# A change to a kernel

A Trainium2 kernel in raw Bass for eight cores. Each change is traced through the code before it is run; then its result is given, and at the end why.

## The inputs

From the reference program:

~~~python
kernel_name = 'mk_sandwich_d1_jaxref_4096_d950ae'
def setup_inputs(seed: int = 0):
    np.random.seed(seed)
    _w = jnp.asarray
    def _L0_attn_setup():
        import jax, jax.numpy as jnp
        import numpy as np
        NUM_HEADS = 32
        NUM_KV_HEADS = 8
        HEAD_DIM = 128
        HIDDEN = 4096
        B, L = (2, 4096)
        def _phi(x):
            return jax.nn.elu(x) + 1.0
        key = jax.random.key(seed)
        ks = jax.random.split(key, 9)
        s = 1.0 / np.sqrt(HIDDEN)
        return {'hidden_states': jax.random.normal(ks[0], (B, L, HIDDEN), jnp.float32), 'Wq': jax.random.normal(ks[1], (HIDDEN, HIDDEN), jnp.float32) * s, 'bq': jnp.zeros((HIDDEN,), jnp.float32), 'Wk': jax.random.normal(ks[2], (NUM_KV_HEADS * HEAD_DIM, HIDDEN), jnp.float32) * s, 'bk': jnp.zeros((NUM_KV_HEADS * HEAD_DIM,), jnp.float32), 'Wv': jax.random.normal(ks[3], (NUM_KV_HEADS * HEAD_DIM, HIDDEN), jnp.float32) * s, 'bv': jnp.zeros((NUM_KV_HEADS * HEAD_DIM,), jnp.float32), 'Wo': jax.random.normal(ks[4], (HIDDEN, HIDDEN), jnp.float32) * s, 'bo': jnp.zeros((HIDDEN,), jnp.float32)}
    _L0_attn_in = _L0_attn_setup()
    def _L0_ffn_setup():
        import jax, jax.numpy as jnp
        import numpy as np
        _TRIPLES = [(1, 2, 3), (1, 4, 5), (1, 7, 6), (2, 4, 6), (2, 5, 7), (3, 4, 7), (3, 6, 5)]
        def _oct_struct():
            S = np.zeros((8, 8, 8), np.float32)
            S[0, 0, 0] = 1.0
            for i in range(1, 8):
                S[0, i, i] = 1.0
                S[i, 0, i] = 1.0
                S[i, i, 0] = -1.0
            for a, b, c in _TRIPLES:
                for x, y, z in ((a, b, c), (b, c, a), (c, a, b)):
                    S[x, y, z] = 1.0
                    S[y, x, z] = -1.0
            return jnp.asarray(S)
        S_OCT = _oct_struct()
        N_EMBD = 4096
        HIDDEN = 10928
        def ternary_dequant(W):
            scale = jnp.mean(jnp.abs(W))
            Wq = scale * jnp.clip(jnp.round(W / scale), -1.0, 1.0)
            return W + jax.lax.stop_gradient(Wq - W)
        def oct_ternary_linear(xp, W):
            Wq = ternary_dequant(W)
            M = jnp.einsum('jik,jod->koid', S_OCT, Wq)
            return jnp.einsum('...id,koid->...ko', xp, M)
        key = jax.random.key(seed)
        k1, k2, k3, k4 = jax.random.split(key, 4)
        B, T = (2, 2048)
        d8, h8 = (N_EMBD // 8, HIDDEN // 8)
        std_in = 1.0 / np.sqrt(N_EMBD)
        std_h = 1.0 / np.sqrt(HIDDEN)
        return {'x': jax.random.normal(k1, (B, T, N_EMBD), jnp.float32), 'w_gate': jax.random.normal(k2, (8, h8, d8), jnp.float32) * std_in, 'w_up': jax.random.normal(k3, (8, h8, d8), jnp.float32) * std_in, 'w_down': jax.random.normal(k4, (8, d8, h8), jnp.float32) * std_h}
    _L0_ffn_in = _L0_ffn_setup()
    _d = {
        "L0_attn_hidden_states": _L0_attn_in["hidden_states"],
        "L0_attn_Wq": _L0_attn_in["Wq"],
        "L0_attn_bq": _L0_attn_in["bq"],
        "L0_attn_Wk": _L0_attn_in["Wk"],
        "L0_attn_bk": _L0_attn_in["bk"],
        "L0_attn_Wv": _L0_attn_in["Wv"],
        "L0_attn_bv": _L0_attn_in["bv"],
        "L0_attn_Wo": _L0_attn_in["Wo"],
        "L0_attn_bo": _L0_attn_in["bo"],
        "L0_ffn_w_gate": _L0_ffn_in["w_gate"],
        "L0_ffn_w_up": _L0_ffn_in["w_up"],
        "L0_ffn_w_down": _L0_ffn_in["w_down"],
    }
    _x0 = _d["L0_attn_hidden_states"]
    _d["L0_attn_hidden_states"] = jax.random.normal(jax.random.fold_in(jax.random.key(seed), 1), (4, 2048, 4096), dtype=_x0.dtype)
    del _x0
    return _d
~~~

## The kernel

This version passes the check below. Parts that the changes do not touch are left out, as marked.

~~~python
import contextlib
import numpy as np
import concourse.bass as bass
import concourse.mybir as mybir
from concourse.bass_utils import run_bass_kernel_spmd
F32 = mybir.dt.float32
I32 = mybir.dt.int32
BF16 = mybir.dt.bfloat16
AF = mybir.ActivationFunctionType
ALU = mybir.AluOpType
AX = mybir.AxisListType
SEQ, OWN, D, DKV = (2048, 1024, 4096, 1024)
H8, D8 = (1366, 512)
NOC = 11
# ... lines 15 to 22 left out
NU = 768
def _oct_singles():
    TR = [(1, 2, 3), (1, 4, 5), (1, 7, 6), (2, 4, 6), (2, 5, 7), (3, 4, 7), (3, 6, 5)]
    S = np.zeros((8, 8, 8), int)
    S[0, 0, 0] = 1
    for i in range(1, 8):
        S[0, i, i] = 1
        S[i, 0, i] = 1
        S[i, i, 0] = -1
    for a, b, c in TR:
        for x, y, z in ((a, b, c), (b, c, a), (c, a, b)):
            S[x, y, z] = 1
            S[y, x, z] = -1
    out = [[] for _ in range(8)]
    for k in range(8):
        sk = -1 if k == 0 else 1
        for j in range(8):
            for i in range(8):
                if S[j, i, k] != 0 and S[j, i, k] * sk < 0:
                    out[k].append((i, j))
    return out
SINGLES = _oct_singles()
assert [len(s) for s in SINGLES] == [1, 3, 3, 3, 3, 3, 3, 3]
def _kv_steps():
    out = []
    nw = 0
    for g in range(4):
# ... lines 50 to 67 stand in the diff
                nw += 1
        assert len(kinds) <= len(secs)
        out += [(s, k[0], k[1], k[2]) for s, k in zip(secs, kinds)]
    assert nw == 132
    return out
KVSTEP = _kv_steps()
KV_AT = {s[0]: b for b, s in enumerate(KVSTEP)}
STAT_SEC = {g: max(s[0] for s in KVSTEP if s[1] == 'S' and s[2] == g) + 1 for g in (1, 2, 3)}
STAT_AT = {v: g for g, v in STAT_SEC.items()}
def _prep_secs():
    ok = [u for u in range(262, 640) if not (u > 390 and u <= 513 and u % 16 in (0, 1, 15))]
    return [ok[i * len(ok) // 132] for i in range(132)]
PSEC = _prep_secs()
# ... lines 81 to 87 stand in the diff
    gu = {}
    for n in range(4 * LN_SLOTS):
# ... lines 90 to 95 stand in the diff
    seq = []
    for r in range(8):
        seq.append(('H', r, r))
        seq += plain[2 * r:2 * r + 2]
    seq.append((0, 0, 0))
    seq += plain[16:]
    assert len(seq) == 30
# ... lines 103 to 105 left out
DH = []
for _k, _i, _j in DSEQ:
    _w = _j if _k == 'H' else 8 + _j
    _h = _i if _k == 'H' else 8 + _i
    if _w not in DW:
# ... lines 111 to 116 stand in the diff
    return p[1] if p[0] == 'H' else 8 + p[1]
DW_LAST = {w: max(n for n, p in enumerate(DSEQ) if _w_of(p) == w) for w in DW}
DH_LAST = {h: max(n for n, p in enumerate(DSEQ) if _h_of(p) == h) for h in DH}
DK_FIRST = {k: min(n for n, p in enumerate(DSEQ) if p[0] == k) for k in range(8)}
DK_LAST = {k: max(n for n, p in enumerate(DSEQ) if p[0] == k) for k in range(8)}
DH_POS = {r: DSEQ.index(('H', r, r)) for r in range(8)}
def build_program():
# ... lines 124 to 144 left out
    wt_d = dint('wt', [2, NOC, 128, 4, 16, 128], BF16)
    dwt_d = dint('dwt', [16, 128, NOC, 512], BF16)
    hb_d = dint('hb', [8, 16, 128, NOC, 256], BF16)
    def sb(name, shape, dt, kb):
        return nc.alloc_sbuf_tensor_at(name, shape, dt, offset=SB0 + int(kb * KB))
# ... lines 150 to 152 left out
    ST = sb('ST', [128, 16, 1024], F32, 64)
    RAW = sb('RAW', [128, 4, 1024], F32, 128)
    WH = sb('WH', [128, 5, 1024], BF16, 144)
    WL = sb('WL', [128, 5, 1024], BF16, 154)
    BG = sb('BG', [128, 3, 1024], F32, 164)
# ... lines 158 to 164 stand in the diff
    VTH = sb('VTH', [128, 2, 4, 129], BF16, 198)
    VTL = sb('VTL', [128, 2, 4, 129], BF16, 200.0625)
    PR = sb('PR', [128, 2, 1024], F32, 164)
    PX = sb('PX', [128, 2, 16, 128], BF16, 172)
# ... lines 169 to 184 left out
    WT = sb('WT', [128, 2, 4, 16, 128], BF16, 112)
# ... lines 186 to 200 left out
    SM = sb('SM', [128, 160], F32, 205.625)
    bq_c = SM[:, 0:32]
    bq1_c = SM[:, 32:64]
    MVs = SM[:, 64:72].rearrange('p (t c) -> p t c', c=2)
# ... lines 205 to 212 left out
    SCP = SM[:, 108:111]
    SCN = SM[:, 112:115]
    NMR = SM[:, 116:117]
    C2 = SM[:, 117:118]
# ... lines 217 to 223 stand in the diff
    cst_in = sem('cst_in')
    x_in = [sem(f'x_in{i}') for i in range(16)]
    XT0, HP0 = 32, 96
    raw_in = [sem(f'raw_in{i}') for i in range(4)]
# ... lines 228 to 239 left out
    wt_in = [sem(f'wt_in{i}') for i in range(2)]
# ... lines 241 to 246 left out
    w_hi, w_lo, w_mm, blk_mm = sem('w_hi'), sem('w_lo'), sem('w_mm'), sem('blk_mm')
    bn, aggr, rsq, dg, mr_mm, mr_cp = sem('bn'), sem('aggr'), sem('rsq'), sem('dg'), sem('mr_mm'), sem('mr_cp')
    c_sub, c_mul, c_hi, c_lo = sem('c_sub'), sem('c_mul'), sem('c_hi'), sem('c_lo')
    absum, abtot, th_mm, thc = sem('absum'), sem('abtot'), sem('th_mm'), sem('thc')
    z_add, k_min, k_exp, k_phi, k_hi, k_lo, v_hi, v_lo = (sem('z_add'), sem('k_min'), sem('k_exp'), sem('k_phi'),
                                                         sem('k_hi'), sem('k_lo'), sem('v_hi'), sem('v_lo'))
# ... lines 253 to 260 left out
    fill_mm, had_ev, wht, pl_add, silu, hmul = sem('fill_mm'), sem('had_ev'), sem('wht'), sem('pl_add'), sem('silu'), sem('hmul')
# ... lines 262 to 271 left out
    def bg_done(b):
        _, kind, g, i = KVSTEP[b]
        if kind == 'S':
            return bn, 32 * g + 2 * i + 2
        if kind == 'W':
# ... lines 277 to 290 left out
    def sp_raw(e, u):
        if u >= 4:
            e.wait_ge(w_lo, u - 3)
        e.dma_start(out=RAW[:, u % 4], in_=wsrc(u)).then_inc(raw_in[u % 4], 16)
    def sp_bg(e, b):
        sec, kind, g, i = KVSTEP[b]
# ... lines 297 to 299 left out
        if kind == 'S':
            row = (1024, 1536, 512, 0)[g] + (i // 4) * 128
            src = x_d[row:row + 128, (i % 4) * 1024:(i % 4 + 1) * 1024]
        elif kind == 'C':
# ... lines 304 to 306 left out
        e.dma_start(out=BG[:, b % 3], in_=src).then_inc(bg_in[b % 3], 16)
# ... lines 308 to 337 left out
    def sp_attn(e):
        e.dma_start(out=IDN[:], in_=id_d).then_inc(cst_in, 16)
        e.dma_start(out=bq_c, in_=bq_d).then_inc(cst_in, 16)
        for i in range(16):
            row = 1024 + (i // 4) * 128
            e.dma_start(out=ST[:, i], in_=x_d[row:row + 128, (i % 4) * 1024:(i % 4 + 1) * 1024]).then_inc(x_in[i], 16)
        for u in range(4):
            sp_raw(e, u)
        for j in range(16):
            e.wait_ge(bn, 2 * j + 2)
            e.dma_start(out=ST[:, j], in_=xf_d[0, j]).then_inc(x_in[j], 16)
        for u in range(4, 7):
            sp_raw(e, u)
        for u in range(NU):
            if u + 7 < NU:
                sp_raw(e, u + 7)
            if u < 256 and u % 16 == 3:
                blk = u // 16
                if blk >= 1:
                    e.wait_ge(z_add, 4 * blk)
                e.dma_start(out=BB[:], in_=bkv_d[blk % 4]).then_inc(bb_in, 16)
            if u + 2 in KV_AT:
                sp_bg(e, KV_AT[u + 2])
# ... lines 361 to 376 left out
            if u - 1 in PREP_AT:
                i = PREP_AT[u - 1]
                e.wait_ge(p_w, 6 * i + 6)
                if i < 88:
                    oc, lay, dcc = i // 8, (i // 4) % 2, i % 4
                    e.dma_start(out=wt_d[lay, oc, :, dcc], in_=PX[:, i % 2]).then_inc(px_out[i % 2], 16)
                else:
                    hc, q = divmod(i - 88, 4)
# ... lines 385 to 408 left out
            if u == 700:
                for i in range(2):
                    e.wait_ge(px_out[i], 16 * 66)
                e.dma_start(out=WT[:, 0], in_=wt_d[0, 0]).then_inc(wt_in[0], 16)
# ... lines 413 to 427 stand in the diff
            if n % 22 == 21 and q < 3 and 1 <= f <= 4:
                if f == 1:
                    e.wait_ge(xo_out, 16 * 8 * (q + 2))
                e.wait_ge(fill_mm, F)
                sp_xt(e, q + 1, 2 * f - 2)
# ... lines 433 to 442 stand in the diff
                sp_h_out(e, n // 2 - 1)
            if F - 2 in LN_GU:
                tau, slot = LN_GU[F - 2]
                sp_ln(e, tau, slot, False)
                if slot >= 12 and slot % 4 == 0:
# ... lines 448 to 455 stand in the diff
        for tt in range(2):
            e.dma_start(out=hb_d[2 * q + tt].rearrange('v p o x -> p v o x')[:, :, oc, :],
                        in_=GH[:, :, tt].rearrange('p v h t -> p v (h t)')).then_inc(h_out, 16)
    def sp_dw(e, t, l):
        n = t * 16 + l
        if n >= 4:
            tp, lp = divmod(n - 4, 16)
            e.wait_ge(dn_mm, 30 * tp + DW_LAST[DW[lp]] + 1)
        e.dma_start(out=DWR[:, n % 4], in_=dwt_d[DW[l]]).then_inc(dw_in[n % 4], 16)
    def sp_dh(e, t, h):
        e.wait_ge(h_out, 32 * NOC * (t // 2 + 1))
        if h < 8:
            n = t * 8 + h
            if n >= 2:
                tp, r = divmod(n - 2, 8)
                e.wait_ge(dn_mm, 30 * tp + DH_LAST[r] + 1)
            e.dma_start(out=HR[:, n % 2], in_=hb_d[t, h].rearrange('p o (h t) -> p o h t', h=2)).then_inc(hr_in[n % 2], 16)
        else:
            i = h - 8
            if t >= 2:
                e.wait_ge(dn_mm, 30 * (t - 2) + DH_LAST[h] + 1)
            e.dma_start(out=hp(t % 2, i), in_=hb_d[t, h].rearrange('p o (h t) -> p o h t', h=2)).then_inc(x_in[t % 2 * 8 + i], 16)
    def sp_x_out(e, t):
        e.wait_ge(d_x, 4 * t + 4)
        e.dma_start(out=out_d[t * 128:t * 128 + 128, :], in_=DX[:]).then_inc(out_out, 16)
# ... lines 481 to 487 stand in the diff
                h, w = _h_of(p), _w_of(p)
                if (t, h) not in seen_h:
                    seen_h.add((t, h))
                    sp_dh(e, t, h)
                if (t, w) not in seen_w:
                    seen_w.add((t, w))
# ... lines 494 to 508 left out
    def act_hi(e, u):
        e.wait_ge(raw_in[u % 4], 16 * (u // 4 + 1))
        if u >= 5:
            e.wait_ge(w_mm, u - 4)
        e.activation(out=WH[:, u % 5], in_=RAW[:, u % 4], func=AF.Copy).then_inc(w_hi, 1)
    def act_c_hi(e, g, j, src):
        n = 16 * g + j
        e.wait_ge(c_mul, n + 1)
        if g == 1:
            e.wait_ge(c_lo, 16)
        if g >= 2:
            e.wait_ge(w_mm, 64 * (g - 1))
        if g == 3 and j == 0:
            e.wait_ge(w_mm, 128)
        e.activation(out=A[g % 2][:, 2 * j:2 * j + 2, 0, :], in_=src.rearrange('p (c t) -> p c t', c=2), func=AF.Copy).then_inc(c_hi, 1)
    def act_mr(e, g, i):
        e.wait_ge(mr_mm, 2 * g + i + 1)
        if g >= 1:
            e.wait_ge(c_lo, 16 * g)
        e.activation(out=MR[:, i], in_=PS[:, 7], func=AF.Copy).then_inc(mr_cp, 1)
    def act_kv_evict(e, blk):
        if blk % 2 == 0:
            for t in range(4):
                n = blk // 2 * 4 + t
                e.wait_ge(k_min, n + 1)
                e.activation(out=P1[:], in_=P1[:], func=AF.Exp).then_inc(k_exp, 1)
# ... lines 535 to 541 stand in the diff
    def act_v_hi(e, blk, t):
        n = blk // 2 * 4 + t
        e.wait_ge(z_add, blk * 4 + t + 1)
        if n >= 2:
# ... lines 546 to 552 stand in the diff
            src = LO if slot == 2 else LX
            e.wait_ge(ln_nm, k + 1)
            for c in range(4):
                e.activation(out=LO[:, c * 1024:c * 1024 + 1024], in_=src[:, c * 1024:c * 1024 + 1024], func=AF.Identity,
                             bias=NMR, scale=RY[:, 0:1]).then_inc(ln_ap, 1)
        if slot >= 9 and slot % 4 == 1:
            m = 4 * tau + (slot - 9) // 4
            for b in range(2):
# ... lines 561 to 563 left out
                e.activation(out=SG[:, 4 * b:4 * b + 4], in_=PS[:, b].rearrange('p (i t) -> p i t', i=4), func=AF.Copy).then_inc(ln_sg, 1)
            e.wait_ge(ln_sg, 2 * m + 2)
            e.wait_ge(xo_out, 16 * m)
            e.activation(out=XO[:, 8:16, 0, :], in_=SG[:], func=AF.Copy, scale=-16.0).then_inc(ln_ph, 1)
        if slot >= 12 and slot % 4 == 0:
            m = 4 * tau + (slot - 12) // 4
            e.wait_ge(ln_w, 6 * m + 6)
            e.activation(out=XO[:, 0:8, 0, :], in_=SG2[:], func=AF.Copy).then_inc(ln_hh, 1)
# ... lines 572 to 587 stand in the diff
                act_v_hi(e, u // 16 - 1, 2)
                act_v_hi(e, u // 16 - 1, 3)
            if u - 2 in STAT_AT:
# ... lines 591 to 599 stand in the diff
                    e.activation(out=KVH[:, 3 * b:3 * b + nh], in_=PS[:, 4 + b, 0:nh * 129].rearrange('p (h v) -> p h v', h=nh)[:, :, 0:128],
                                 func=AF.Copy).then_inc(kvt_hi, 1)
            if q_head(u, 0):
                s, m = q_head(u, 0)
# ... lines 604 to 611 left out
                e.activation(out=QH[:, n % 2], in_=QP3[:], func=AF.Copy).then_inc(q_hi, 1)
            if q_head(u, 3):
# ... lines 614 to 618 left out
                    e.wait_ge(xs_out, 256)
                    e.wait_ge(w_mm, 256)
                e.activation(out=A0[:, m, 0, :], in_=PS[:, 2 + n % 2], func=AF.Copy, scale=RC[:, m // 4:m // 4 + 1]).then_inc(at_hi, 1)
            if u in LN_AT:
# ... lines 623 to 629 stand in the diff
                    e.wait_ge(wht, 6 * (n - 1))
                    if n % 2 == 1:
                        e.wait_ge(h_hl, n // 2)
                if n == 1 and f == 0:
                    for t in range(4):
                        e.wait_ge(o_out[t], 16 * 16)
# ... lines 636 to 645 stand in the diff
                act_ln(e, *LN_GU[F])
        act_h_plain(e, 43)
        act_h_had(e, 43)
    def act_silu(e, n):
        e.wait_ge(pl_add, 4 * n + 4)
        e.activation(out=GG[:, 0:1], in_=GF[:, 0:1], func=AF.Silu, scale=SCN[:, 0:1]).then_inc(silu, 1)
        e.activation(out=GG[:, 1:8], in_=GF[:, 1:8], func=AF.Silu, scale=SCP[:, 0:1]).then_inc(silu, 1)
    def act_h_plain(e, g):
        e.wait_ge(hmul, 2 * g + 2)
        e.wait_ge(h_out, 32 * g)
        e.activation(out=GH[:, 8:16, :, 0, :], in_=GF[:].rearrange('p k (a t) -> p k a t', a=2), func=AF.Copy, scale=-16.0).then_inc(h_ph, 1)
    def act_h_had(e, g):
        e.wait_ge(h_w, 6 * g + 6)
        e.activation(out=GH[:, 0:8, :, 0, :], in_=GE[1][:].rearrange('p k (a t) -> p k a t', a=2), func=AF.Copy).then_inc(h_hh, 1)
    def act_down(e):
        for t in range(8):
            for r in range(8):
# ... lines 663 to 667 left out
                e.activation(out=DE[:, r], in_=PS[:, 0], func=AF.Copy).then_inc(d_ev, 1)
# ... lines 669 to 671 left out
    def dve_lo(e, u):
        e.wait_ge(w_hi, u + 1)
        e.tensor_tensor(out=WL[:, u % 5], in0=RAW[:, u % 4], in1=WH[:, u % 5], op=ALU.subtract).then_inc(w_lo, 1)
    def dve_rsqrt(e, s_, n, var, scale, w):
        ve, y, t = VE[:, 0:w], RY[:, 0:w], RT[:, 0:w]
        e.tensor_scalar(out=ve, in0=var, scalar1=scale, scalar2=EPS_LN, op0=ALU.mult, op1=ALU.add).then_inc(s_, 1)
        e.wait_ge(s_, n + 1)
        e.tensor_scalar(out=t.bitcast(I32), in0=ve.bitcast(I32), scalar1=1, scalar2=None, op0=ALU.arith_shift_right).then_inc(s_, 1)
        e.wait_ge(s_, n + 2)
        e.tensor_tensor(out=y.bitcast(I32), in0=MAG[:, 0:w].bitcast(I32), in1=t.bitcast(I32), op=ALU.subtract).then_inc(s_, 1)
        for i in range(3):
            k = n + 3 + 4 * i
            e.wait_ge(s_, k)
            e.tensor_tensor(out=t, in0=y, in1=y, op=ALU.mult).then_inc(s_, 1)
            e.wait_ge(s_, k + 1)
            e.tensor_tensor(out=t, in0=t, in1=ve, op=ALU.mult).then_inc(s_, 1)
            e.wait_ge(s_, k + 2)
            e.tensor_scalar(out=t, in0=t, scalar1=-0.5, scalar2=1.5, op0=ALU.mult, op1=ALU.add).then_inc(s_, 1)
            e.wait_ge(s_, k + 3)
            e.tensor_tensor(out=y, in0=y, in1=t, op=ALU.mult).then_inc(s_, 1)
    def dve_bn(e, g, i, src):
        if g >= 1:
            e.wait_ge(aggr, 4 * g)
        for h in range(2):
            e.bn_stats(out=BNS[:, i // 4, (i % 4) * 2 + h], in_=src[:, h * 512:h * 512 + 512]).then_inc(bn, 1)
    def dve_stat(e, g):
# ... lines 698 to 711 stand in the diff
        for t in range(4):
            e.tensor_scalar(out=DG[:, t * 128:t * 128 + 128], in0=IDN[:], scalar1=RY[:, t:t + 1], scalar2=None, op0=ALU.mult).then_inc(dg, 1)
    def dve_c(e, g, j, src):
        n = 16 * g + j
        s3 = src.rearrange('p (c t) -> p c t', c=2)
        e.wait_ge(mr_cp, 2 * g + 2)
        for c in range(2):
            e.tensor_tensor(out=s3[:, c], in0=s3[:, c], in1=MR[:, 0], op=ALU.subtract).then_inc(c_sub, 1)
# ... lines 720 to 722 left out
    def dve_c_lo(e, g, j, src):
        n = 16 * g + j
        e.wait_ge(c_hi, n + 1)
        e.tensor_tensor(out=A[g % 2][:, 2 * j:2 * j + 2, 1, :], in0=src.rearrange('p (c t) -> p c t', c=2),
                        in1=A[g % 2][:, 2 * j:2 * j + 2, 0, :], op=ALU.subtract).then_inc(c_lo, 1)
    def dve_z(e, blk, t):
        if t < 3:
            e.wait_ge(blk_mm, 3 * blk + t + 1)
# ... lines 731 to 770 stand in the diff
            dve_v_lo(e, blk, 0)
            dve_z(e, blk, 2)
            dve_v_lo(e, blk, 1)
            dve_z(e, blk, 3)
    def dve_prep(e, i):
# ... lines 776 to 786 left out
        e.scalar_tensor_tensor(out=t8, in0=raw, scalar=TH[:, lay:lay + 1], in1=PA[:], op0=ALU.is_gt, op1=ALU.subtract).then_inc(p_t, 1)
        e.wait_ge(p_t, i + 1)
        e.tensor_tensor(out=PB[:, 0:4], in0=t8[:, 0:4], in1=t8[:, 4:8], op=ALU.add).then_inc(p_w, 1)
        e.tensor_tensor(out=PB[:, 4:8], in0=t8[:, 0:4], in1=t8[:, 4:8], op=ALU.subtract).then_inc(p_w, 1)
# ... lines 791 to 793 left out
        e.tensor_tensor(out=a4[:, :, 0], in0=b4[:, :, 0], in1=b4[:, :, 1], op=ALU.add).then_inc(p_w, 1)
        e.tensor_tensor(out=a4[:, :, 1], in0=b4[:, :, 0], in1=b4[:, :, 1], op=ALU.subtract).then_inc(p_w, 1)
# ... lines 796 to 798 left out
        e.tensor_tensor(out=x2[:, :, 0], in0=a2[:, :, 0], in1=a2[:, :, 1], op=ALU.add).then_inc(p_w, 1)
        e.tensor_tensor(out=x2[:, :, 1], in0=a2[:, :, 0], in1=a2[:, :, 1], op=ALU.subtract).then_inc(p_w, 1)
    def dve_level(e, s_, n, dst, src, lev):
# ... lines 802 to 806 left out
        e.tensor_tensor(out=dv[:, :, 0], in0=sv[:, :, 0], in1=sv[:, :, 1], op=ALU.add).then_inc(s_, 1)
        e.tensor_tensor(out=dv[:, :, 1], in0=sv[:, :, 0], in1=sv[:, :, 1], op=ALU.subtract).then_inc(s_, 1)
    def dve_ln(e, tau, slot):
        if slot in (0, 1, 5, 6):
# ... lines 811 to 823 left out
            if h:
                e.wait_ge(ln_bn, 8 * k + 8)
                e.bn_aggr(out=MVs[:, 0], in_=BNS[:, 0].rearrange('p a b -> p (a b)')).then_inc(ln_ag, 1)
# ... lines 827 to 829 left out
                dve_rsqrt(e, ln_rs, 15 * k, MVs[:, 0, 1:2], 1.0, 1)
                e.wait_ge(ln_rs, 15 * k + 15)
                e.scalar_tensor_tensor(out=NMR, in0=MVs[:, 0, 0:1], scalar=-1.0, in1=RY[:, 0:1], op0=ALU.mult, op1=ALU.mult).then_inc(ln_nm, 1)
        if slot in (3, 4):
# ... lines 834 to 836 left out
            for c in range(2 * (slot - 3), 2 * (slot - 3) + 2):
                e.tensor_tensor(out=LX[:, c * 1024:c * 1024 + 1024], in0=LX[:, c * 1024:c * 1024 + 1024], in1=LO[:, c * 1024:c * 1024 + 1024],
                                op=ALU.add).then_inc(ln_add, 1)
        if slot >= 10:
            m = 4 * tau + (slot - 10) // 4
            if slot % 4 == 2:
                e.wait_ge(ln_ph, m + 1)
                e.scalar_tensor_tensor(out=XO[:, 8:16, 1, :], in0=SG[:], scalar=-16.0, in1=XO[:, 8:16, 0, :], op0=ALU.mult,
                                       op1=ALU.subtract).then_inc(ln_pl, 1)
# ... lines 846 to 852 left out
        if slot >= 12 and slot % 4 == 0:
            m = 4 * tau + (slot - 12) // 4
            e.wait_ge(ln_hh, m + 1)
            e.tensor_tensor(out=XO[:, 0:8, 1, :], in0=SG2[:], in1=XO[:, 0:8, 0, :], op=ALU.subtract).then_inc(ln_hl, 1)
    def dve_o_evict(e, s, cb):
        n = s * 8 + cb
        for t in range(4):
# ... lines 860 to 864 left out
            e.tensor_tensor(out=OS[t][:], in0=PS[:, 4 + t], in1=BO[n % 2][:], op=ALU.add).then_inc(o_ev, 1)
    def dve_attn(e):
        for i in range(16):
            e.wait_ge(x_in[i], 16)
            dve_bn(e, 0, i, ST[:, i])
        e.wait_ge(cst_in, 32)
        e.wait_ge(ini, 5)
        dve_stat(e, 0)
# ... lines 873 to 884 stand in the diff
                dve_lo(e, u + 3)
            if u < 13:
                e.wait_ge(x_in[u + 3], 32)
                dve_c(e, 0, u + 3, ST[:, u + 3])
            if u < 14:
                dve_c_lo(e, 0, u + 2, ST[:, u + 2])
# ... lines 891 to 895 left out
            if u - 1 in KV_AT and KVSTEP[KV_AT[u - 1]][1] == 'C':
                b = KV_AT[u - 1]
                dve_c_lo(e, KVSTEP[b][2], KVSTEP[b][3], BG[:, b % 3])
# ... lines 899 to 902 left out
            if u in KV_AT:
                b = KV_AT[u]
                _, kind, g, i = KVSTEP[b]
                e.wait_ge(bg_in[b % 3], 16 * (b // 3 + 1))
                if kind == 'S':
                    dve_bn(e, g, i, BG[:, b % 3])
                elif kind == 'C':
                    dve_c(e, g, i, BG[:, b % 3])
                else:
                    lay = (g // 4) % 2 if g < 88 else 2
                    col = g // 8 * 4 + g % 4 if g < 88 else g - 88
                    e.reduce_sum(out=RED[:, lay, col:col + 1], in_=BG[:, b % 3], axis=AX.X, apply_absolute_value=True).then_inc(absum, 1)
# ... lines 915 to 917 left out
            if u == 259:
                e.wait_ge(th_mm, 1)
                for dst, k in ((TH, 0.5), (NTH, -0.5), (SCP, 0.125), (SCN, -0.125)):
                    e.tensor_scalar(out=dst, in0=PS[:, 7, 0:3], scalar1=k / NW, scalar2=None, op0=ALU.mult).then_inc(thc, 1)
            if u == 260:
                e.wait_ge(kvt_hi, 3)
                for b, nh in enumerate((3, 3, 2)):
                    kvb = PS[:, 4 + b, 0:nh * 129].rearrange('p (h v) -> p h v', h=nh)
                    e.tensor_scalar(out=RC[:, 3 * b:3 * b + nh], in0=kvb[:, :, 128], scalar1=EPS_AT, scalar2=None, op0=ALU.add).then_inc(ks_add, 1)
                e.wait_ge(ks_add, 4)
                e.reciprocal(out=RC, in_=RC).then_inc(ks_rec, 1)
                for b, nh in enumerate((3, 3, 2)):
                    kvb = PS[:, 4 + b, 0:nh * 129].rearrange('p (h v) -> p h v', h=nh)
                    e.tensor_tensor(out=KVL[:, 3 * b:3 * b + nh], in0=kvb[:, :, 0:128], in1=KVH[:, 3 * b:3 * b + nh], op=ALU.subtract).then_inc(kvt_lo, 1)
            if q_head(u, 0):
# ... lines 933 to 940 left out
                else:
                    e.wait_ge(v_lo, 32)
                e.tensor_scalar(out=QP1[:], in0=PS[:, n % 2], scalar1=bq_c[:, m:m + 1], scalar2=0.0, op0=ALU.add, op1=ALU.min).then_inc(q_min, 1)
                e.wait_ge(q_exp, n + 1)
                e.scalar_tensor_tensor(out=QP3[:], in0=PS[:, n % 2], scalar=bq1_c[:, m:m + 1], in1=QP1[:], op0=ALU.add, op1=ALU.max).then_inc(q_phi, 1)
            if q_head(u, 1):
# ... lines 947 to 949 left out
                e.tensor_tensor(out=QL[:, n % 2], in0=QP3[:], in1=QH[:, n % 2], op=ALU.subtract).then_inc(q_lo, 1)
            if q_head(u, 3):
# ... lines 952 to 954 left out
                e.scalar_tensor_tensor(out=A0[:, m, 1, :], in0=PS[:, 2 + n % 2], scalar=RC[:, m // 4:m // 4 + 1], in1=A0[:, m, 0, :],
                                       op0=ALU.mult, op1=ALU.subtract).then_inc(at_lo, 1)
            if o_blk(u):
                dve_o_evict(e, *o_blk(u))
            if u in PREP_AT:
                dve_prep(e, PREP_AT[u])
            if u in LN_AT:
                dve_ln(e, *LN_AT[u])
# ... lines 963 to 976 stand in the diff
                    e.wait_ge(h_w, 6 * g + 6)
                dve_level(e, wht, 6 * n, GF[:], GE[n % 2][:], 0)
                if n >= 2 and n % 2 == 0:
                    dve_h_lo(e, g)
# ... lines 981 to 983 left out
            if f >= 4:
                a = f - 4
                e.wait_ge(fill_mm, F + 1)
                e.tensor_tensor(out=GF[:, 2 * a:2 * a + 2], in0=GF[:, 2 * a:2 * a + 2], in1=PS[:, 2 + F % 6].rearrange('p (k t) -> p k t', k=2),
                                op=ALU.add).then_inc(pl_add, 1)
        dve_h(e, 43)
        dve_h_lo(e, 43)
    def dve_h(e, g):
# ... lines 992 to 998 left out
        e.scalar_tensor_tensor(out=GH[:, 8:16, :, 1, :].rearrange('p k a t -> p (k a) t'), in0=GF[:].rearrange('p k (a t) -> p (k a) t', a=2), scalar=-16.0,
                               in1=GH[:, 8:16, :, 0, :].rearrange('p k a t -> p (k a) t'), op0=ALU.mult, op1=ALU.subtract).then_inc(h_pl, 1)
# ... lines 1001 to 1003 left out
    def dve_h_lo(e, g):
        e.wait_ge(h_hh, g + 1)
        e.tensor_tensor(out=GH[:, 0:8, :, 1, :].rearrange('p k a t -> p (k a) t'), in0=GE[1][:].rearrange('p k (a t) -> p (k a) t', a=2),
                        in1=GH[:, 0:8, :, 0, :].rearrange('p k a t -> p (k a) t'), op=ALU.subtract).then_inc(h_hl, 1)
    def dve_down(e):
        e.tensor_tensor(out=C2, in0=SCP[:, 2:3], in1=SCP[:, 2:3], op=ALU.mult).then_inc(d_ag, 1)
        for t in range(8):
# ... lines 1011 to 1020 left out
            e.scalar_tensor_tensor(out=DF[:, 0], in0=DF[:, 0], scalar=-1.0, in1=PS[:, 0], op0=ALU.mult, op1=ALU.subtract).then_inc(d_add, 1)
            e.wait_ge(d_add, 8 * t + 1)
            e.bn_stats(out=BNS[:, 0, 0], in_=DF[:, 0]).then_inc(d_bn, 1)
            for k in range(1, 8):
                e.wait_ge(dn_mm, 30 * t + DK_LAST[k] + 1)
                e.tensor_tensor(out=DF[:, k], in0=DF[:, k], in1=PS[:, k], op=ALU.add).then_inc(d_add, 1)
# ... lines 1027 to 1029 left out
            e.bn_aggr(out=MVs[:, 0], in_=BNS[:, 0].rearrange('p a b -> p (a b)')).then_inc(d_ag, 1)
            e.wait_ge(d_ag, t + 2)
            dve_rsqrt(e, d_rs, 16 * t, MVs[:, 0, 1:2], C2, 1)
# ... lines 1033 to 1035 left out
            e.scalar_tensor_tensor(out=NMR, in0=MVs[:, 0, 0:1], scalar=-1.0, in1=RS, op0=ALU.mult, op1=ALU.mult).then_inc(d_nm, 1)
            e.wait_ge(dx_in, 16 * (t + 1))
            for c in range(4):
                e.wait_ge(d_ap, 4 * t + c + 1)
                e.tensor_tensor(out=DX[:, c * 1024:c * 1024 + 1024], in0=DX[:, c * 1024:c * 1024 + 1024],
                                in1=DF[:, 2 * c:2 * c + 2].rearrange('p k o -> p (k o)'), op=ALU.add).then_inc(d_x, 1)
    def pe_unit_tm(e, u, X, banks):
        j = u % 16
        for t in range(4):
            for cc in range(2):
# ... lines 1046 to 1049 left out
                e.matmul(out=PS[:, banks + t], lhsT=xh, rhs=wh, start=first, stop=False)
                e.matmul(out=PS[:, banks + t], lhsT=xh, rhs=wl, start=False, stop=False)
                ins = e.matmul(out=PS[:, banks + t], lhsT=xl, rhs=wh, start=False, stop=last)
            if t == 3:
                ins.then_inc(w_mm, 1)
            elif j == 15:
# ... lines 1056 to 1058 left out
    def pe_kv(e, blk, t):
        n = blk // 2 * 4 + t
        h0 = blk % 4 // 2 * 4
        e.wait_ge(v_lo, n + 1)
        e.wait_ge(k_lo, n + 1)
        for hh in range(4):
            h = h0 + hh
            bank, col = 4 + h // 3, h % 3 * 129
            kh, kl = KTH[:, t, hh * 128:hh * 128 + 128], KTL[:, t, hh * 128:hh * 128 + 128]
            first, last = n in (0, 4) and h in (0, 3, 6), n >= 28 and t == 3
            e.matmul(out=PS[:, bank, col:col + 129], lhsT=kh, rhs=VTH[:, n % 2, hh], start=first, stop=False, skip_group_check=True)
            e.matmul(out=PS[:, bank, col:col + 128], lhsT=kh, rhs=VTL[:, n % 2, hh, 0:128], start=False, stop=False, skip_group_check=True)
            ins = e.matmul(out=PS[:, bank, col:col + 129], lhsT=kl, rhs=VTH[:, n % 2, hh], start=False, stop=last, skip_group_check=True)
        ins.then_inc(kv_mm, 1)
    def pe_mr(e, g, i):
# ... lines 1074 to 1076 left out
        e.matmul(out=PS[:, 7], lhsT=ONE[:], rhs=DG[:], start=True, stop=True).then_inc(mr_mm, 1)
    def pe_q(e, u):
        s = 0 if u < 512 else 1
        m, j = divmod(u - UQ[s], 4)
# ... lines 1081 to 1083 left out
        for cc in range(8):
            c = 8 * j + cc
            wh, wl = WH[:, u % 5, cc * 128:cc * 128 + 128], WL[:, u % 5, cc * 128:cc * 128 + 128]
            e.matmul(out=PS[:, n % 2], lhsT=wh, rhs=A1[:, c, 0, :], start=j == 0 and cc == 0, stop=False)
            e.matmul(out=PS[:, n % 2], lhsT=wh, rhs=A1[:, c, 1, :], start=False, stop=False)
            ins = e.matmul(out=PS[:, n % 2], lhsT=wl, rhs=A1[:, c, 0, :], start=False, stop=j == 3 and cc == 7)
        ins.then_inc(w_mm, 1)
    def pe_at(e, s, m):
# ... lines 1092 to 1098 left out
        e.matmul(out=PS[:, 2 + n % 2], lhsT=KVH[:, h], rhs=QH[:, n % 2], start=True, stop=False)
        e.matmul(out=PS[:, 2 + n % 2], lhsT=KVH[:, h], rhs=QL[:, n % 2], start=False, stop=False)
        e.matmul(out=PS[:, 2 + n % 2], lhsT=KVL[:, h], rhs=QH[:, n % 2], start=False, stop=True).then_inc(at_mm, 1)
    def pe_ln(e, tau, slot):
        if slot >= 8 and slot % 4 == 0 and slot < 24:
# ... lines 1104 to 1106 left out
            for b in range(2):
                if m >= 1:
                    e.wait_ge(ln_sg, 2 * m - 1 + b)
                for i in range(4):
                    c = (4 * b + i) * 512 + d * 128
                    ins = e.transpose(out=PS[:, b, i * 128:i * 128 + 128], in_=LO[:, c:c + 128], identity=IDN[:])
                ins.then_inc(ln_tr, 1)
    def pe_attn(e):
# ... lines 1115 to 1118 left out
        for u in range(NU):
            e.wait_ge(w_lo, u + 1)
            if u < 256:
# ... lines 1122 to 1124 left out
                if u % 16 == 0 and blk >= 1:
                    e.wait_ge(z_add, 4 * blk - 3)
                for t in pe_unit_tm(e, u, A[g % 2], 0):
                    if blk >= 1:
                        e.wait_ge(z_add, 4 * blk - 3 + t)
            elif u in range(UQ[0], UO[0]) or u in range(UQ[1], UO[1]):
                if u == 256:
                    e.wait_ge(z_add, 64)
# ... lines 1133 to 1135 left out
            else:
                s = 0 if u < 512 else 1
                cb, j = divmod(u - UO[s], 16)
# ... lines 1139 to 1158 left out
            if u == 257:
                e.wait_ge(abtot, 1)
                e.wait_ge(mr_cp, 8)
                e.matmul(out=PS[:, 7, 0:3], lhsT=ONE[:], rhs=R3, start=True, stop=True).then_inc(th_mm, 1)
            if q_head(u, 1):
                pe_at(e, *q_head(u, 1))
            if u in LN_AT:
# ... lines 1166 to 1172 stand in the diff
                e.wait_ge(wt_in[n % 2], 16 * (n // 2 + 1))
            if F == 0:
                e.wait_ge(at_lo, 64)
# ... lines 1176 to 1184 stand in the diff
                for half in range(2):
                    r = 2 * f + half
                    if n % 22 == 0:
                        e.wait_ge(x_in[r], XT0 + 16 * (q + 1))
                    for dcc in range(4):
                        w = WT[:, n % 2, dcc, r]
                        for hl in range(2):
                            ins = e.matmul(out=PS[:, bank, half * 256:half * 256 + 256].rearrange('p (a t) -> p a t', a=2), lhsT=w,
                                           rhs=XT[:, r, :, dcc, hl, :], start=dcc == 0 and hl == 0, stop=dcc == 3 and hl == 1)
            else:
                for half in range(2):
                    items = SINGLES[2 * (f - 4) + half]
                    for m, (i, j) in enumerate(items):
                        if n % 22 == 0:
                            e.wait_ge(x_in[8 + i], XT0 + 16 * (q + 1))
                        for dcc in range(4):
                            w = WT[:, n % 2, dcc, 8 + j]
                            for hl in range(2):
                                ins = e.matmul(out=PS[:, bank, half * 256:half * 256 + 256].rearrange('p (a t) -> p a t', a=2), lhsT=w,
                                               rhs=XT[:, 8 + i, :, dcc, hl, :], start=m == 0 and dcc == 0 and hl == 0,
                                               stop=m == len(items) - 1 and dcc == 3 and hl == 1)
            ins.then_inc(fill_mm, 1)
            if F in LN_GU:
                pe_ln(e, *LN_GU[F])
    def pe_down(e):
        for t in range(8):
            for n, p in enumerate(DSEQ):
# ... lines 1212 to 1215 left out
                if k == 'H':
# ... lines 1217 to 1222 left out
                    elif t >= 1:
# ... lines 1224 to 1226 left out
                else:
# ... lines 1228 to 1230 left out
                    if n == DK_FIRST[k]:
                        if k == 0:
                            e.wait_ge(d_ev, 8 * t + 8)
                        elif t >= 1:
                            e.wait_ge(d_add, 8 * (t - 1) + k + 1)
                        else:
                            e.wait_ge(pl_add, 4 * 88)
                            e.wait_ge(had_ev, 4 * 88)
                first = k == 'H' or n == DK_FIRST[k]
                last = k == 'H' or n == DK_LAST[k]
                for hc in range(NOC):
                    for hl in range(2):
                        ins = e.matmul(out=PS[:, bank], lhsT=lhs[:, hc, hl], rhs=DWR[:, l % 4, hc], start=first and hc == 0 and hl == 0,
                                       stop=last and hc == NOC - 1 and hl == 1)
                ins.then_inc(dn_mm, 1)
    with nc.Block() as blk:
# ... lines 1247 to 1262 left out
        def b_pool(e):
            e.memset(ONE[:], 1.0).then_inc(ini, 1)
            e.memset(MAG.bitcast(I32), 1597463007).then_inc(ini, 1)
            e.memset(VTH[:, :, :, 128:129], 1.0).then_inc(ini, 1)
            e.memset(RED[:], 0.0).then_inc(ini, 1)
            e.memset(VTL[:, :, :, 128:129], 0.0).then_inc(ini, 1)
# ... lines 1269 to 1275 left out
def kernel(**inputs):
# ... lines 1277 to 1296 left out
    for core in range(N_CORES):
# ... lines 1298 to 1304 left out
        in_maps.append(m)
    nc = build_program()
    res = run_bass_kernel_spmd(nc, in_maps, core_ids=list(range(N_CORES)))
    y = np.empty((4, SEQ, D), np.float32)
    for core in range(N_CORES):
# ... lines 1310 to 1312 left out
~~~

## The check

Each version is built for the chip and then run in the instruction-level simulator with its race detector on. The run must end, and the outputs must be finite and agree with the reference within bounds. A version can fail by a data race, a semaphore race, a deadlock, NaN or inf, wrong values, a read of memory that it has not written, or a refusal by the build. The simulator fills memory that was never written with NaN and refuses most reads of bytes that still belong to an earlier tile.

## Change 1, to the kernel above

~~~diff
--- before.py
+++ after.py
@@ -50,18 +50,22 @@
         secs = [g * 64 + l for l in range(13 if g == 0 else 1, 64) if l % 16 != 0]
         kinds = []
         if g < 3:
-            kinds += [('S', g + 1, i) for i in range(16)]
-            rest = secs[16:]
-            nc_ = 0
-            for n in range(len(rest)):
-                left = len(rest) - n
-                if n >= 6 and nc_ < 16 and (n % 2 == 0 or left <= 16 - nc_):
+            ns_, nc_, wait = 0, 0, 0
+            for n, sec in enumerate(secs):
+                if sec % 16 == 15 or sec < 17:
+                    kinds.append(('W', nw, 0))
+                    nw += 1
+                elif ns_ < 16:
+                    kinds.append(('S', g + 1, ns_))
+                    ns_ += 1
+                elif wait >= 6 and nc_ < 16 and (n % 2 == 0 or len(secs) - n <= 16 - nc_ + 2):
                     kinds.append(('C', g + 1, nc_))
                     nc_ += 1
                 else:
                     kinds.append(('W', nw, 0))
                     nw += 1
-            assert nc_ == 16
+                    wait += ns_ == 16
+            assert nc_ == 16 and (secs[0] + 22) % 16 < 10
         else:
             while nw < 132:
                 kinds.append(('W', nw, 0))
@@ -81,7 +85,7 @@
 PREP_AT = {u: i for i, u in enumerate(PSEC)}
 LN_SLOTS = 25
 def _ln_secs():
-    ok = [u for u in range(646, 768) if u % 16 not in (0, 1)]
+    ok = [u for u in range(644, 768) if u % 16 not in (0, 1, 15)]
     at = {}
     for n in range(4 * LN_SLOTS):
         at[ok[n]] = (n // LN_SLOTS, n % LN_SLOTS)
@@ -90,6 +94,26 @@
         gu[12 + 3 * n] = (4 + n // LN_SLOTS, n % LN_SLOTS)
     return at, gu
 LN_AT, LN_GU = _ln_secs()
+def _fills():
+    out = []
+    for n in range(88):
+        if n == 0:
+            for f in range(4):
+                out += [(n, f), (n + 1, f)]
+            out += [(n, f) for f in range(4, 8)]
+        elif n == 1:
+            out += [(n, f) for f in range(4, 8)]
+        else:
+            out += [(n, f) for f in range(8)]
+    return out
+FILLS = _fills()
+HAD_NO = {nf: h + 1 for h, nf in enumerate([nf for nf in FILLS if nf[1] < 4])}
+XT_PLAIN = []
+for _k in range(8):
+    for _i, _j in SINGLES[_k]:
+        if 8 + _i not in XT_PLAIN:
+            XT_PLAIN.append(8 + _i)
+assert len(XT_PLAIN) == 8
 def _down_order():
     plain = [(k, i, j) for j in range(1, 8) for k in range(1, 8) for (i, jj) in SINGLES[k] if jj == j]
     assert len(plain) == 21
@@ -111,6 +135,7 @@
         DW.append(_w)
     if _h not in DH:
         DH.append(_h)
+HP_NO = {h - 8: n for n, h in enumerate([h for h in DH if h >= 8])}
 def _w_of(p):
     return p[2] if p[0] == 'H' else 8 + p[2]
 def _h_of(p):
@@ -158,7 +183,7 @@
     MR = sb('MR', [128, 2, 512], F32, 176)
     DG = sb('DG', [128, 512], F32, 180)
     BB = sb('BB', [128, 512], F32, 182)
-    Z = sb('Z', [128, 2, 512], F32, 184)
+    Z = (sb('Z0', [128, 512], F32, 184), sb('Z1', [128, 512], F32, 186), DG)
     P1 = sb('P1', [128, 512], F32, 188)
     KTH = sb('KTH', [128, 4, 512], BF16, 190)
     KTL = sb('KTL', [128, 4, 512], BF16, 194)
@@ -217,7 +242,7 @@
     RS = SM[:, 118:119]
     PS = es.enter_context(nc.psum_tensor('PS', [128, 8, 512], F32))
     def hp(par, i):
-        n = par * 8 + i
+        n = par * 8 + HP_NO[i]
         return HP[:, n] if n < 11 else HP2[:, n - 11]
     def sem(name):
         return es.enter_context(nc.semaphore(name))
@@ -413,15 +438,15 @@
     def sp_xt(e, q, v):
         e.dma_start(out=XT[:, v], in_=xt_d[q, v]).then_inc(x_in[v], 16)
     def sp_gate_up(e):
+        e.wait_ge(w_lo, NU)
+        e.dma_start(out=WT[:, 1], in_=wt_d[1, 0]).then_inc(wt_in[1], 16)
         e.wait_ge(xo_out, 16 * 8)
         e.wait_ge(w_mm, NU)
-        for v in range(16):
+        for v in list(range(8)) + XT_PLAIN:
             sp_xt(e, 0, v)
-        e.wait_ge(w_lo, NU)
-        e.dma_start(out=WT[:, 1], in_=wt_d[1, 0]).then_inc(wt_in[1], 16)
         sp_o_out(e, 1, 7)
         for F in range(88 * 8):
-            n, f = divmod(F, 8)
+            n, f = FILLS[F]
             q = n // 22
             if F == 2:
                 sp_ln(e, 4, 0, True)
@@ -433,10 +458,10 @@
                 sp_xt(e, q + 1, 2 * f - 1)
             if n % 22 == 0 and n > 0 and f == 0:
                 e.wait_ge(fill_mm, F)
-                for v in range(8, 16):
+                for v in XT_PLAIN:
                     sp_xt(e, q, v)
-            if f == 0 and 1 <= n < 87:
-                e.wait_ge(fill_mm, 8 * n)
+            if (n == 1 and f == 4) or (f == 0 and 2 <= n < 87):
+                e.wait_ge(fill_mm, F)
                 lay, oc = (n + 1) % 2, ((n + 1) % 22) // 2
                 e.dma_start(out=WT[:, (n + 1) % 2], in_=wt_d[lay, oc]).then_inc(wt_in[(n + 1) % 2], 16)
             if f == 6 and n >= 2 and n % 2 == 0:
@@ -448,8 +473,12 @@
                     sp_ln_out(e, tau, (slot - 12) // 4)
             if n == 87 and f in (1, 2, 3, 4):
                 sp_dw(e, 0, f - 1)
-            if n == 87 and f in (5, 6):
-                sp_dh(e, 0, f - 5)
+            if n == 87 and f == 5:
+                sp_dh(e, 0, 0)
+                sp_dh(e, 0, 1)
+                for h in [h for h in DH if h >= 8][:5]:
+                    e.wait_ge(fill_mm, F - 1)
+                    sp_dh(e, 0, h)
     def sp_h_out(e, g):
         q, oc = divmod(g, NOC)
         e.wait_ge(h_hl, g + 1)
@@ -481,7 +510,7 @@
     def sp_down(e):
         e.wait_ge(fill_mm, 88 * 8)
         dw_n, dh_n = 4, 0
-        seen_h = {(0, 0), (0, 1)}
+        seen_h = {(0, 0), (0, 1)} | {(0, h) for h in [h for h in DH if h >= 8][:5]}
         seen_w = {(0, w) for w in DW[:4]}
         for t in range(8):
             for n, p in enumerate(DSEQ):
@@ -535,7 +564,7 @@
                 e.wait_ge(k_phi, n + 1)
                 if blk >= 2:
                     e.wait_ge(kv_mm, blk // 2 * 4)
-                e.activation(out=KTH[:, t], in_=Z[:, t % 2], func=AF.Copy).then_inc(k_hi, 1)
+                e.activation(out=KTH[:, t], in_=Z[(4 * blk + t) % 3][:], func=AF.Copy).then_inc(k_hi, 1)
         else:
             act_v_hi(e, blk, 0)
             act_v_hi(e, blk, 1)
@@ -546,7 +575,7 @@
             e.wait_ge(kv_mm, n - 1)
         else:
             e.wait_ge(ini, 5)
-        e.activation(out=VTH[:, n % 2, :, 0:128], in_=Z[:, t % 2].rearrange('p (h v) -> p h v', h=4), func=AF.Copy).then_inc(v_hi, 1)
+        e.activation(out=VTH[:, n % 2, :, 0:128], in_=Z[(4 * blk + t) % 3][:].rearrange('p (h v) -> p h v', h=4), func=AF.Copy).then_inc(v_hi, 1)
     def act_ln(e, tau, slot):
         if slot in (2, 7):
             k = 2 * tau + (slot == 7)
@@ -572,16 +601,19 @@
     def act_attn(e):
         act_hi(e, 0)
         act_mr(e, 0, 0)
+        act_hi(e, 1)
         act_mr(e, 0, 1)
-        for j in range(3):
+        act_hi(e, 2)
+        for j in range(2):
             act_c_hi(e, 0, j, ST[:, j])
-        act_hi(e, 1)
-        act_hi(e, 2)
         for u in range(NU):
             if u + 3 < NU:
                 act_hi(e, u + 3)
-            if u < 13:
-                act_c_hi(e, 0, u + 3, ST[:, u + 3])
+            if u < 14:
+                act_c_hi(e, 0, u + 2, ST[:, u + 2])
+            if u - 1 in KV_AT and KVSTEP[KV_AT[u - 1]][1] == 'C':
+                b = KV_AT[u - 1]
+                act_c_hi(e, KVSTEP[b][2], KVSTEP[b][3], BG[:, b % 3])
             if u % 16 == 0 and 16 <= u <= 256:
                 act_kv_evict(e, u // 16 - 1)
             if u % 16 == 2 and 18 <= u <= 258 and (u // 16 - 1) % 2 == 1:
@@ -591,9 +623,6 @@
                 act_mr(e, STAT_AT[u - 2], 0)
             if u - 4 in STAT_AT:
                 act_mr(e, STAT_AT[u - 4], 1)
-            if u in KV_AT and KVSTEP[KV_AT[u]][1] == 'C':
-                b = KV_AT[u]
-                act_c_hi(e, KVSTEP[b][2], KVSTEP[b][3], BG[:, b % 3])
             if u == 260:
                 e.wait_ge(kv_mm, 32)
                 for b, nh in enumerate((3, 3, 2)):
@@ -623,7 +652,7 @@
                 act_ln(e, *LN_AT[u])
     def act_gate_up(e):
         for F in range(88 * 8):
-            n, f = divmod(F, 8)
+            n, f = FILLS[F]
             if f < 4:
                 e.wait_ge(fill_mm, F + 1)
                 if n >= 2 and f == 0:
@@ -636,10 +665,12 @@
                 e.activation(out=GE[n % 2][:, 2 * f:2 * f + 2], in_=PS[:, 2 + F % 6].rearrange('p (k t) -> p k t', k=2),
                              func=AF.Copy).then_inc(had_ev, 1)
             if f == 1 and n >= 1:
-                if n % 2 == 1:
+                if n % 2 == 0:
+                    act_h_plain(e, n // 2 - 1)
+                elif n > 1:
                     act_silu(e, n - 1)
-                else:
-                    act_h_plain(e, n // 2 - 1)
+            if f == 4 and n == 1:
+                act_silu(e, 0)
             if f == 4 and n >= 2 and n % 2 == 0:
                 act_h_had(e, n // 2 - 1)
             if F in LN_GU:
@@ -698,14 +729,17 @@
         e.wait_ge(bn, 32 * g + 32)
         if g >= 1:
             e.wait_ge(dg, 8 * g)
+            e.wait_ge(rsq, 15 * g)
         for t in range(4):
             e.bn_aggr(out=MVs[:, t], in_=BNS[:, t].rearrange('p a b -> p (a b)')).then_inc(aggr, 1)
         e.wait_ge(aggr, 4 * g + 4)
-        dve_rsqrt(e, rsq, 15 * g, MVs[:, :, 1], 1.0, 4)
         if g >= 1:
             e.wait_ge(mr_mm, 2 * g)
+            nb = STAT_SEC[g] // 16
+            e.wait_ge(k_lo if nb % 2 else v_lo, 4 * ((nb + 1) // 2))
         for t in range(4):
             e.tensor_scalar(out=DG[:, t * 128:t * 128 + 128], in0=IDN[:], scalar1=MVs[:, t, 0:1], scalar2=None, op0=ALU.mult).then_inc(dg, 1)
+        dve_rsqrt(e, rsq, 15 * g, MVs[:, :, 1], 1.0, 4)
     def dve_dg_r(e, g):
         e.wait_ge(rsq, 15 * g + 15)
         e.wait_ge(mr_mm, 2 * g + 1)
@@ -731,40 +765,46 @@
         else:
             e.wait_ge(w_mm, 16 * (blk + 1))
         e.wait_ge(bb_in, 16 * (blk + 1))
-        if t < 2:
+        n = 4 * blk + t
+        if t < 3:
             if blk >= 1:
                 e.wait_ge(k_lo if blk % 2 else v_lo, 4 * ((blk + 1) // 2))
         else:
-            e.wait_ge(v_lo if blk % 2 else k_lo, blk // 2 * 4 + t - 1)
-        e.tensor_tensor(out=Z[:, t % 2], in0=PS[:, t], in1=BB[:], op=ALU.add).then_inc(z_add, 1)
+            e.wait_ge(v_lo if blk % 2 else k_lo, blk // 2 * 4 + 1)
+        if n % 3 == 2:
+            e.wait_ge(mr_mm, 2 + 2 * sum(16 * (blk + 1) > STAT_SEC[g] for g in (1, 2, 3)))
+        e.tensor_tensor(out=Z[n % 3][:], in0=PS[:, t], in1=BB[:], op=ALU.add).then_inc(z_add, 1)
     def dve_k_min(e, blk, t):
         e.wait_ge(z_add, 4 * blk + t + 1)
         if blk // 2 * 4 + t >= 1:
             e.wait_ge(k_phi, blk // 2 * 4 + t)
-        e.tensor_scalar(out=P1[:], in0=Z[:, t % 2], scalar1=0.0, scalar2=None, op0=ALU.min).then_inc(k_min, 1)
+        e.tensor_scalar(out=P1[:], in0=Z[(4 * blk + t) % 3][:], scalar1=0.0, scalar2=None, op0=ALU.min).then_inc(k_min, 1)
     def dve_k_phi(e, blk, t):
         e.wait_ge(k_exp, blk // 2 * 4 + t + 1)
-        e.scalar_tensor_tensor(out=Z[:, t % 2], in0=Z[:, t % 2], scalar=1.0, in1=P1[:], op0=ALU.add, op1=ALU.max).then_inc(k_phi, 1)
+        e.scalar_tensor_tensor(out=Z[(4 * blk + t) % 3][:], in0=Z[(4 * blk + t) % 3][:], scalar=1.0, in1=P1[:], op0=ALU.add, op1=ALU.max).then_inc(k_phi, 1)
     def dve_k_lo(e, blk, t):
         e.wait_ge(k_hi, blk // 2 * 4 + t + 1)
-        e.tensor_tensor(out=KTL[:, t], in0=Z[:, t % 2], in1=KTH[:, t], op=ALU.subtract).then_inc(k_lo, 1)
+        e.tensor_tensor(out=KTL[:, t], in0=Z[(4 * blk + t) % 3][:], in1=KTH[:, t], op=ALU.subtract).then_inc(k_lo, 1)
     def dve_v_lo(e, blk, t):
         n = blk // 2 * 4 + t
         e.wait_ge(v_hi, n + 1)
-        e.tensor_tensor(out=VTL[:, n % 2, :, 0:128], in0=Z[:, t % 2].rearrange('p (h v) -> p h v', h=4), in1=VTH[:, n % 2, :, 0:128],
+        e.tensor_tensor(out=VTL[:, n % 2, :, 0:128], in0=Z[(4 * blk + t) % 3][:].rearrange('p (h v) -> p h v', h=4), in1=VTH[:, n % 2, :, 0:128],
                         op=ALU.subtract).then_inc(v_lo, 1)
     def dve_kv_evict(e, blk):
         if blk % 2 == 0:
             dve_z(e, blk, 0)
             dve_k_min(e, blk, 0)
             dve_z(e, blk, 1)
-            for t in range(4):
+            dve_k_phi(e, blk, 0)
+            dve_k_min(e, blk, 1)
+            dve_z(e, blk, 2)
+            dve_k_lo(e, blk, 0)
+            dve_z(e, blk, 3)
+            for t in range(1, 4):
                 dve_k_phi(e, blk, t)
                 if t < 3:
                     dve_k_min(e, blk, t + 1)
                 dve_k_lo(e, blk, t)
-                if t < 2:
-                    dve_z(e, blk, t + 2)
         else:
             dve_z(e, blk, 0)
             dve_z(e, blk, 1)
@@ -873,12 +913,12 @@
         e.tensor_scalar(out=bq1_c, in0=bq_c, scalar1=1.0, scalar2=None, op0=ALU.add).then_inc(ks_add, 1)
         dve_lo(e, 0)
         dve_dg_r(e, 0)
+        dve_lo(e, 1)
         for j in range(3):
             e.wait_ge(x_in[j], 32)
             dve_c(e, 0, j, ST[:, j])
             if j >= 1:
                 dve_c_lo(e, 0, j - 1, ST[:, j - 1])
-        dve_lo(e, 1)
         dve_lo(e, 2)
         for u in range(NU):
             if u + 3 < NU:
@@ -963,14 +1003,14 @@
     def dve_gate_up(e):
         dve_o_evict(e, 1, 7)
         for F in range(88 * 8):
-            n, f = divmod(F, 8)
+            n, f = FILLS[F]
             g = n // 2 - 1
             if f == 0 and n >= 2 and n % 2 == 0:
                 dve_h(e, g)
             if F in LN_GU:
                 dve_ln(e, *LN_GU[F])
             if f == 4:
-                e.wait_ge(had_ev, 4 * n + 4)
+                e.wait_ge(had_ev, HAD_NO[(n, 3)])
                 if n % 2 == 1:
                     e.wait_ge(silu, n + 1)
                 elif n >= 2:
@@ -1166,7 +1206,7 @@
                 pe_ln(e, *LN_AT[u])
     def pe_gate_up(e):
         for F in range(88 * 8):
-            n, f = divmod(F, 8)
+            n, f = FILLS[F]
             q = n // 22
             bank = 2 + F % 6
             if f == 0:
@@ -1176,9 +1216,9 @@
             if F in (2, 3, 4, 5):
                 e.wait_ge(o_ev, 59 + F)
             if F >= 6:
-                pn, pf = divmod(F - 6, 8)
+                pn, pf = FILLS[F - 6]
                 if pf < 4:
-                    e.wait_ge(had_ev, 4 * pn + pf + 1)
+                    e.wait_ge(had_ev, HAD_NO[(pn, pf)])
                 else:
                     e.wait_ge(pl_add, 4 * pn + pf - 3)
             if f < 4:
~~~

### Trace

1. The diff in order.
- `_kv_steps`: new placement of S, C and W steps (BG slots, `bn`, `c_*`, `absum`).
- `_ln_secs`: slots from 644, skipping remainders 0, 1 and 15.
- `FILLS`, `HAD_NO`, `XT_PLAIN`, `HP_NO`: new tables.
- `Z`: three tiles, the third being DG; `hp` is renumbered.
- `sp_gate_up`: WT[1] load first, XT order, prefetch points, early `sp_dh`; `seen_h` follows.
- ACT: K/V reads of `Z[(4*blk+t)%3]`, prelude order, `act_c_hi` one section later, `act_silu` for n=1.
- DVE: `dve_stat`, `dve_z`, K eviction order, prelude, `HAD_NO` waits. PE: `FILLS` and `HAD_NO`.

2. `_kv_steps`, g=0. `secs` is 13..63 without multiples of 16, 48 entries. 13, 14, 15 are W; 17..30 give 14 S, 31 is W, 33 and 34 finish S, so STAT_SEC[1]=35. W at 35..40 makes `wait` 6. C falls at 41, 43, 45; 47 is W. At 49, n=33, 48-33=15 <= 16-3+2=15, so C runs 49..61 and `nc_` is 16.

For g=1, 65..78 and 81, 82 are S, STAT is 83, and C starts at 90: three to 94, seven to 109, six to 124, again 16. g=2 has the same residues, STAT 147. (13+22)%16=3 and (65+22)%16=7 satisfy the assert. W totals 16+28+28=72, and g=3 has exactly 60 sections for the other 60. `nw == 132` holds.

3. Does C still find its means? `act_mr` runs at STAT+2 and STAT+4; the first C is at STAT+6 or later, and `dve_c` waits `mr_cp, 2*g+2`. `act_c_hi` now sits at ACT iteration sec+1 and `dve_c_lo` at DVE iteration sec+1, with `c_mul` and `c_hi` linking them. ACT at u first needs `w_mm >= u-1` for `act_hi(u+3)`, which PE reaches from weights split long before. No C has sec%16==15, so none lands on an iteration with u%16==0. The order closes.

4. The prelude. ACT: hi 0, mr 0, hi 1, mr 1, hi 2, c_hi 0 and 1, then c_hi(u+2) in the loop. DVE: lo 0, dg_r, lo 1, then c and c_lo. `dve_lo(1)` needs `w_hi` 2, which follows only `mr_mm` 1, from the first DG. c_lo(u+2) at DVE u needs c_hi(u+2) at ACT u, which needs c_mul from DVE u-1 or the prelude. No cycle.

5. Can Z overwrite live data? Slot n%3 was last used by n-3. For t=0,1,2 that is the previous block's t=1,2,3, and the wait asks for all four `k_lo` or `v_lo`. For t=3 it is this block's t=0, covered by `blk // 2 * 4 + 1`. Each `k_lo` follows `k_hi`, each `v_lo` follows `v_hi`, so ACT's reads are covered too.

The K order z0, min0, z1, phi0, min1, z2, lo0, z3 never asks for a later entry: phi0 needs exp0, which needs min0; lo0 needs hi0, which ACT issues before exp1. The loop then continues phi1, min2, lo1 up to lo3. P1 is protected by `k_phi`.

6. Can DG serve PE while Z writes it? For n%3==2, `dve_z` waits `mr_mm` 2, or 4 from the eviction at 48, 6 from 96, 8 from 160. Those counts say PE has read both DG versions of each statistic already begun.

In the other direction `dve_stat` waits on the previous block: nb = 2, 5, 9 gives `v_lo` 4, `k_lo` 12, `k_lo` 20, exactly all evictions before it. At 35 this includes block 1's t=2,3; ACT's half is at u=34. The DVE half's position and that of `pe_mr` are in left-out lines; nothing printed contradicts the order. The `rsq, 15*g` wait puts the MVs write behind the previous rsqrt's read, which `dg, 8*g` already covers through `dve_dg_r`. The aggr wait supplies the read-after-write that the Trainium skill requires even on one Vector queue.

7. `_ln_secs`: 644..654 gives 11 entries, seven rows of 13 give 91, total 102 >= 100. The last used is 764, so a one-iteration follower at 765 still exists. `q_head(u, 3)` for head 31 ends near 643. SP's LN guards are left out; the LN chain itself is carried by semaphores.

8. `FILLS` starts (0,0),(1,0),...,(0,3),(1,3), then (0,4..7),(1,4..7); from F=16 it equals divmod. `HAD_NO` is 1..8 in that issue order and 4n+f+1 later. PE at F=7 waits `had_ev` 2 for bank 3; F=14 waits `pl_add` 1 for bank 4. ACT evicts and DVE adds in the same list order, so counts agree. DVE at F=8 waits 7, at F=12 waits 8 and `silu` 2. ACT's `act_silu(e, 0)` at F=12 needs `pl_add` 4, complete at F=11. No cycle.

9. Does GE[1] get written too early at F=1? The line `e.wait_ge(o_out[t], 16 * 16)` still precedes it. SP issues `sp_o_out(e, 1, 7)` without any fill wait, and DVE evicts it first, so it arrives. XT tiles for n=1 were already awaited by n=0.

10. WT. WT[1] occupies 128..144, which is RAW; `w_lo, NU` covers its last reader. WT[0] is reloaded at (1,4), F=12, after `fill_mm` 12, which is all of n=0. WT[1] for n=3 is at F=16, after all of n=1.

11. Early HP loads. F=701, wait `fill_mm` 700: all four Hadamard fills of n=87 are done. Five tiles of 11*256*2=5632 B take 28160 B, inside the 32768 B of XT 0..7 if HP and XT share a base (left out). Plain fills read XT 8..15 only. `x_in[i]` is past every XT wait by then. `h_out` for q=0 is long done. `seen_h` drops the same five, and `hp` is used by loader and reader alike. `DH` has eight plain entries, so `HP_NO` covers 0..7.

12. Forecast. No printed line leads to a failure. The riskiest access is Z's third slot in DG, closed by the `mr_mm` wait in `dve_z` and the `k_lo`/`v_lo` wait in `dve_stat`; next is the early HP load, closed by `fill_mm, F - 1`. What remains is layout and LN guards in unseen lines. The version is expected to pass.

Verdict before the run: it passes the check (chance of passing: 77 in 100).

### Result

The version passed the check. It also gave the right result on a Trainium2 chip.

## Why change 1 passed

A near version failed with a data race:

~~~text
RaceCondition: Single-core race (core 0)
WRITE(WT_82) without proper synchronization with prior op READ(WT_82) which is PE instruction #19275, but this WRITE is only synchronized with PE instructions through #19273. The current op is SDMA packets on HWDGE queue of SP (qSPDynamicHW) engines 0,1,2,3,4,5,6,7,8,9,10,11,12,13,14,15 (#1468 on engine 0).
Prior Instruction I-40347 :  PE Matmult out=[dt.float32@PS_set+2048:[[4096, 128], [1, 256]]] in=[dt.bfloat16@XT_81_set+16512:[[32768, 128], [1024, 2], [1, 128]], dt.bfloat16@WT_82_set+1024:[[16384, 128], [1, 128]]] start_tensor_calc=False stop_tensor_calc=False tile_size=(128, 128) tile_position=(0, 0) 
[cut]
~~~

From that version to this one:

~~~diff
--- before.py
+++ after.py
@@ -461,6 +461,6 @@
                 for v in XT_PLAIN:
                     sp_xt(e, q, v)
-            if f == 0 and 1 <= n < 87:
-                e.wait_ge(fill_mm, 8 * n)
+            if (n == 1 and f == 4) or (f == 0 and 2 <= n < 87):
+                e.wait_ge(fill_mm, F)
                 lay, oc = (n + 1) % 2, ((n + 1) % 22) // 2
                 e.dma_start(out=WT[:, (n + 1) % 2], in_=wt_d[lay, oc]).then_inc(wt_in[(n + 1) % 2], 16)
~~~

The easiest place to break is the reload of `WT[:, 0]` for n=2, because `FILLS` runs the fills of n=0 and n=1 interleaved. Positions 0 to 7 hold the Hadamard fills of both; n=0's plain fills, which still read `WT[:, 0]`, are positions 8 to 11. The printed version reloads at (n == 1, f == 4), F=12, after `e.wait_ge(fill_mm, F)`, so all twelve fills up to n=0's last have completed. From n=2 on, `FILLS` equals the old order and F equals 8n.

The near version waits `8 * n` at n=1, f=0, that is `fill_mm` 8. That covers positions 0 to 7 only, so the load may overwrite weights that n=0's plain fills read. The message matches. WT offset 1024 is slot 0, dcc 0, tile 8. XT offset 16512 is tile 8 with hl=1. PS offset 2048 is bank 4, which is `2 + F % 6` for F=8, fill (0, 4). Ordering through #19273 likely ends at the eighth fill; #19275 lies beyond it.

The deciding rule comes from the code: a count wait must reach the last reader in the new order. In the kernel before the change, `8 * n` was right because `divmod(F, 8)` finished n=0 at F=7.

The trace in hindsight. Step 10 decided it: it puts the reload of WT[0] at F=12, "after `fill_mm` 12, which is all of n=0". That is the exact line in which the near version differs, though the trace treated it briefly and named Z's slot in DG and the early HP load as riskier. Steps 6, 7 and 11 leaned on left-out lines: the order of `pe_mr`, SP's LN guards, and the base of HP. The pass leaves no fault there in the simulator run, and the chip run gave right values.

To carry over. When a change reorders work that a cumulative semaphore counts, recompute each wait's number in the new order and check that it reaches the last reader of the buffer about to be rewritten, here the plain fills moved behind the next n's Hadamard fills.
